# A change to a kernel

A Trainium2 kernel in Tile. Each change is traced through the code before it is run; then its result is given, and at the end why.

## The inputs

From the reference program:

~~~python
kernel_name = 'mk_cond_resid_d1_seqx_r2_0a40cd'
_drawn_inputs = setup_inputs
def setup_inputs(seed: int=0):
    np.random.seed(seed)
    _w = jnp.asarray
    def _rec_inputs():
        import jax
        import jax.numpy as jnp
        _rk = jax.random.key(seed)
        x = -0.000125 + 0.9999 * jax.random.normal(jax.random.fold_in(_rk, 1), (8, 512, 512), jnp.float32)
        _lenS = 512 - jax.random.randint(jax.random.fold_in(_rk, 7), (8,), 0, max(1, 512 // 4) + 1, jnp.int32)
        _lenS2 = 512 - jax.random.randint(jax.random.fold_in(_rk, 8), (8,), 0, max(1, 512 // 4) + 1, jnp.int32)
        cond_1024 = -0.00493535 + 1.00056 * jax.random.normal(jax.random.fold_in(_rk, 11), (8, 512), jnp.float32)
        return (x, cond_1024)
    x, cond_1024 = _rec_inputs()
    def _L0_cond_setup():
        import jax, jax.numpy as jnp
        import numpy as np
        INPUT_DIM = 512
        LATENT_DIM = 512
        key = jax.random.key(seed)
        ks = jax.random.split(key, 8)
        B, T = (64, 256)
        concat_dim = INPUT_DIM + LATENT_DIM
        s = lambda fan_in: 1.0 / np.sqrt(fan_in)
        return {'x': jax.random.normal(ks[0], (B, T, INPUT_DIM), dtype=jnp.float32), 'h0': jax.random.normal(ks[1], (B, LATENT_DIM), dtype=jnp.float32), 'w_W': jax.random.uniform(ks[2], (concat_dim, 2 * LATENT_DIM), jnp.float32, -s(concat_dim), s(concat_dim)), 'w_b': jax.random.uniform(ks[3], (2 * LATENT_DIM,), jnp.float32, -s(concat_dim), s(concat_dim)), 'wx_W': jax.random.uniform(ks[4], (INPUT_DIM, LATENT_DIM), jnp.float32, -s(INPUT_DIM), s(INPUT_DIM)), 'wx_b': jax.random.uniform(ks[5], (LATENT_DIM,), jnp.float32, -s(INPUT_DIM), s(INPUT_DIM)), 'wh_W': jax.random.uniform(ks[6], (LATENT_DIM, LATENT_DIM), jnp.float32, -s(LATENT_DIM), s(LATENT_DIM)), 'wh_b': jax.random.uniform(ks[7], (LATENT_DIM,), jnp.float32, -s(LATENT_DIM), s(LATENT_DIM))}
    _L0_cond_all = _L0_cond_setup()
    _L0_cond_in = {k: v for k, v in _L0_cond_all.items() if k in ('w_W', 'w_b', 'wx_W', 'wx_b', 'wh_W', 'wh_b')}
    del _L0_cond_all
    return {'x': x, 'cond_1024': cond_1024, 'L0_cond_w_W': _L0_cond_in['w_W'], 'L0_cond_w_b': _L0_cond_in['w_b'], 'L0_cond_wx_W': _L0_cond_in['wx_W'], 'L0_cond_wx_b': _L0_cond_in['wx_b'], 'L0_cond_wh_W': _L0_cond_in['wh_W'], 'L0_cond_wh_b': _L0_cond_in['wh_b']}
def setup_inputs(seed=0):
    import zlib
    import numpy as np
    out = dict(_drawn_inputs(seed))
    spreads = {}
    factors = {'L0_cond_w_b': 25.789, 'L0_cond_wx_b': 2.765, 'L0_cond_wh_b': 5.617}
    for name, (base, spread) in spreads.items():
        noise = np.random.default_rng([zlib.crc32(name.encode()), seed]).standard_normal(out[name].shape)
        drawn = base * np.exp(spread * noise) if base else spread * noise
        out[name] = jnp.asarray(drawn.astype(out[name].dtype))
    for name, factor in factors.items():
        out[name] = (out[name] * factor).astype(out[name].dtype)
    return out
~~~

## The kernel

This version passes the check below.

~~~python
from contextlib import ExitStack
import concourse.bass as bass
import concourse.tile as tile
from concourse import mybir
from concourse._compat import with_exitstack
F32 = mybir.dt.float32
BF16 = mybir.dt.bfloat16
AF = mybir.ActivationFunctionType
ALU = mybir.AluOpType
PSUM = bass.MemoryType.PSUM
P = 128
NQ = 4
GS = 4
B = 8
HU = 64
DVE_FILL = 23
IDLE = 4
LAST = 4
SYNC = mybir.DependencyInfo(mybir.DependencyClass.Sync, mybir.DependencyReason.DATA)
ORDER = "A0 A1 A2 A3 D0 D1 D2 D3 H2 H3"
FIRST = "A0 x A1 x A2 x A3 D0 D1 D2 D3 H0 H1 H2 H3"
BANKS = {"A": 256, "D": 128, "H": 64}
HALF = 192
WIDE = 384
SUMS = ((2,), (2,), (2, 1), (2, 1), (1,), (1, 3), (3,), (3, 3))
Q01, Q23 = slice(0, 64), slice(64, 128)
COLS = slice(64, 448)
SC = slice(128, 512)
XP = {"A": slice(0, 256), "X": slice(256, 384), "D": slice(384, 512), "H": slice(512, 576)}
@with_exitstack
def tile_cond_rnn_residual(
    ctx: ExitStack,
    tc: tile.TileContext,
    x: bass.AP,
    xh: bass.AP,
    wx_d: bass.AP,
    wa_d: bass.AP,
    wd_d: bass.AP,
    wd3_d: bass.AP,
    bias_d: bass.AP,
    out: bass.AP,
    TC: int,
):
    nc = tc.nc
    NCH = x.shape[0]
    T = NCH * TC
    NG = T // GS
    const = ctx.enter_context(tc.tile_pool(name="const", bufs=1))
    xin_p = ctx.enter_context(tc.tile_pool(name="xin", bufs=4))
    out_p = ctx.enter_context(tc.tile_pool(name="outp", bufs=3))
    work = ctx.enter_context(tc.tile_pool(name="work", bufs=4))
    psum = ctx.enter_context(tc.tile_pool(name="psum", bufs=1, space=PSUM))
    xins = {}
    NX = NQ * TC * B // 2
    head = const.tile([P, NX + NQ * B], F32, name="head")
    nc.scalar.dma_start(out=head, in_=xh)
    hin = head[:, NX:].rearrange("p (k b) -> p k b", k=NQ)
    def load_x(c, half=slice(0, 2)):
        if c < NCH:
            if c not in xins:
                xins[c] = xin_p.tile([P, 2, NQ, TC * B // 2], F32, tag="xin", name=f"xin_{c}")
            nc.sync.dma_start(
                out=xins[c][:, half], in_=x[c].rearrange("p (e k n) -> p e k n", e=2, k=NQ)[:, half]
            )
    def x_of(c, k, t, n):
        e, t = divmod(t, TC // 2)
        if c == 0 and e == 0:
            first = head[:, :NX].rearrange("p (k n) -> p k n", k=NQ)
            return first[:, k, t * B : (t + n) * B]
        return xins[c][:, e, k, t * B : (t + n) * B]
    rows4 = const.tile([P, 512], F32, name="rows4")
    nc.vector.memset(rows4, 0.0)
    nc.scalar.dma_start(out=rows4[0:128:32], in_=bias_d)
    wx = const.tile([P, NQ, NQ, 384], F32, name="wx")
    for k in range(NQ):
        nc.sync.dma_start(out=wx[:, k], in_=wx_d[k])
    wa = const.tile([P, NQ, NQ, 256], F32, name="wa")
    for k in range(NQ):
        nc.sync.dma_start(out=wa[:, k], in_=wa_d[k])
    wd = const.tile([P, NQ, NQ, 128], F32, name="wd")
    nc.sync.dma_start(out=wd[:, :3], in_=wd_d)
    nc.sync.dma_start(out=wd[:, 3], in_=wd3_d)
    load_x(0, 1)
    def pair(n, name, rows, slots):
        return const.tile([P, 2, rows, slots], F32, name=name).rearrange("p c n s -> p n c s")
    NH = 2 * GS
    hT = [[pair(n, f"hT{n}{i}", 32, 3) for i in range(NH)] for n in "AB"]
    md0 = [[pair(n, f"md0{n}{i}", 32, m) for i in range(2)] for n, m in (("A", 2), ("B", 3))]
    md1 = [[pair(n, f"md1{n}{i}", 32, m) for i in range(2)] for n, m in (("A", 2), ("B", 3))]
    hd0 = [[pair(n, f"hd0{n}{i}", B, 3) for i in range(2)] for n in "AB"]
    zeros = const.tile([P, 512], F32, name="zeros")
    nc.vector.memset(zeros, 0.0)
    none = const.tile([P, 128], BF16, name="none")
    nc.vector.memset(none, 0.0)
    ones = const.tile([P, NQ, 32], F32, name="ones")
    nc.vector.memset(ones, 0.0)
    for j in range(NQ):
        nc.vector.memset(ones[32 * j : 32 * j + 1, j], 1.0)
    nc.scalar.activation(const.tile([P, 1], F32, name="table"), zeros[:, :1], AF.Sigmoid)
    for n, t_ in enumerate(hd0[0] + hd0[1] + md0[0] + md0[1] + hT[0] + hT[1] + md1[1]):
        (nc.vector if n < DVE_FILL else nc.gpsimd).memset(t_, 0.0)
    for t_ in md0[1]:
        nc.gpsimd.memset(t_[:, :, :, 1], 1.0)
    for t_ in hd0[0] + hd0[1]:
        nc.gpsimd.memset(t_[:, :, :, 1], -1.0)
    idle = const.tile([P, IDLE], F32, name="idle")
    tw = [const.tile([P, 2, 2, WIDE], F32, name=f"tw{n}") for n in range(4)]
    sx = [[const.tile([P, 2, GS * B], F32, name=f"sx{n}{q}") for q in range(2)] for n in range(4)]
    step_bias = const.tile([P, HALF], F32, name="stepbias")
    xs = [const.tile([P, 576], F32, name=f"xs{n}") for n in range(2)]
    u2 = const.tile([P, WIDE], F32, name="u2")
    u3 = const.tile([P, WIDE], F32, name="u3")
    both = const.tile([P, WIDE], F32, name="both")
    def state(hf, i, slot=2):
        s = i % GS
        return hT[hf][i % NH][:, B * s : B * s + B, :, slot]
    ctx.enter_context(tc.manual_schedule())
    banks = [
        {n: psum.tile([P, w], F32, name=f"{n}{q}") for n, w in BANKS.items()}
        for q in range(2)
    ]
    xps = [psum.tile([P, 512], F32, name=f"xp{q}") for q in range(2)]
    def mm(out_, lhsT, rhs, start=False):
        nc.tensor.matmul(
            out_, lhsT, rhs, start=start, stop=False, skip_group_check=True
        )
    for t_ in list(banks[0].values()) + list(banks[1].values()):
        mm(t_, none, none[:, :1].broadcast_to([P, t_.shape[1]]), start=True)
    def warm():
        mm(xps[1], zeros[:, :128], zeros)
    mm(xps[1], zeros[:, :128], zeros, start=True)
    warm()
    mm(xps[0], ones.rearrange("p j m -> p (j m)"), rows4, start=True)
    bias = const.tile([P, 512], F32, name="bias")
    nc.vector.tensor_copy(bias, xps[0])
    for t_ in xs:
        nc.gpsimd.memset(t_[:, :64], 0.0)
        nc.gpsimd.tensor_copy(t_[:, 64:128], bias[:, :64])
        nc.gpsimd.tensor_copy(t_[:, 512:], bias[:, 448:])
    for hf in range(2):
        for slot in (0, 2):
            nc.vector.tensor_copy(
                state(hf, 0, slot), hin[:, 2 * hf : 2 * hf + 2].rearrange("p c b -> p b c")
            )
    written = {}
    def act(key, out_, in_, func, **kw):
        inst = nc.scalar.activation(out_, in_, func, **kw).ins
        if key in written:
            tc.declare_no_dep(inst, written[key], reason="ordered through VectorE")
        written[key] = inst
        return inst
    def seed(g):
        nc.scalar.copy(xps[g % 2][:, COLS], bias[:, COLS])
    def prefill(g):
        c, t0 = divmod(g * GS, TC)
        for k in range(NQ):
            for j in range(NQ):
                mm(
                    xps[g % 2][32 * j : 32 * j + 32, 64:448],
                    x_of(c, k, t0, GS),
                    wx[:, k, j, :],
                )
            yield
    def prefill_two():
        yield from prefill(2)
        yield from prefill(3)
    def source(g, c0, c1):
        return xs[g % 2][:, c0:c1] if g else xps[0][:, c0 - 64 : c1 - 64]
    def spread(g, names):
        for n in names:
            skip = 64 if n == "A" and not g else 0
            nc.scalar.copy(banks[g % 2][n][:, skip:], source(g, XP[n].start + skip, XP[n].stop))
    def turn_x(g, e):
        c0 = XP["X"].start + 32 * e
        nc.vector.transpose(md1[e // 2][g % 2][:, :, e % 2, 1 + e // 2], source(g, c0, c0 + 32))
    def wx_of(kh, nh):
        return wx[:, 2 * kh : 2 * kh + 2, 2 * nh : 2 * nh + 2]
    def x_half(o, n, kh):
        return x_of(o // 2, slice(2 * kh, 2 * kh + 2), 8 * (o % 2) + GS * n, GS)
    def weight_sum(n, k=slice(0, 2), j=slice(0, 2)):
        a, b = [
            (wx_of(0, 1), wx_of(0, 0)),
            (wx_of(1, 1), tw[0]),
            (wx_of(1, 1), wx_of(0, 1)),
            (wx_of(1, 0), tw[1]),
        ][n]
        at = (slice(0, P), k, j)
        nc.vector.tensor_tensor(tw[n][at], a[at], b[at], ALU.subtract)
    def x_sum(o, n):
        t_ = [q[o % 2] for q in sx]
        a, b, op = [
            (x_half(o, 1, 0), x_half(o, 1, 1), ALU.add),
            (t_[0], x_half(o, 0, 0), ALU.subtract),
            (x_half(o, 0, 0), x_half(o, 1, 0), ALU.subtract),
            (x_half(o, 0, 1), t_[1], ALU.subtract),
        ][n]
        nc.gpsimd.tensor_tensor(t_[n], a, b, op)
    def products(o):
        t_ = [q[o % 2] for q in sx]
        p1 = (0, x_half(o, 0, 0), wx_of(0, 0))
        p2 = (0, x_half(o, 0, 1), wx_of(1, 0))
        p3 = (0, t_[3], wx_of(1, 1))
        p4 = (1, x_half(o, 1, 1), tw[3])
        p6 = (0, t_[1], tw[1])
        p7 = (1, t_[2], tw[2])
        def pair(left, right, k, c0=0, c1=WIDE):
            for j in range(NQ):
                bank, lhs, rhs = left if j < 2 else right
                mm(
                    xps[bank][32 * j : 32 * j + 32, COLS.start + c0 : COLS.start + c1],
                    lhs[:, k],
                    rhs[:, k, j % 2, c0:c1],
                    start=right is p7 and k == 0 and j >= 2,
                )
        def shared(k):
            for j in range(NQ):
                c0 = HALF * (1 - j // 2)
                mm(
                    xps[j // 2][32 * j : 32 * j + 32, COLS.start : COLS.start + HALF],
                    t_[0][:, k],
                    tw[0][:, k, j % 2, c0 : c0 + HALF],
                )
        pair(p1, p7, 0)
        yield
        pair(p1, p7, 1)
        yield
        pair(p2, p6, 0)
        yield
        pair(p2, p6, 1)
        yield
        pair(p4, p3, 0, 0, 288)
        yield
        pair(p4, p3, 0, 288)
        shared(0)
        yield
        shared(1)
        pair(p4, p3, 1, 0, 96)
        yield
        pair(p4, p3, 1, 96)
        yield
    def take(it, n=None):
        while n is None or n > 0:
            if next(it, it) is it:
                return
            n = None if n is None else n - 1
    def x_side():
        for o in range(2, NG // 2):
            yield from products(o)
    seed(1)
    take(prefill(0))
    warm()
    later = x_side()
    first = {1: prefill(1), 2: prefill_two()}
    weight_sum(0)
    spread(0, "HDA")
    for e in range(NQ):
        turn_x(0, e)
    pool_done = {}
    summed = []
    for i in range(T):
        g, s = divmod(i, GS)
        c, t = divmod(i, TC)
        ps = banks[g % 2]
        if t == 0 and c > 0:
            load_x(c + 3)
        if t == 0:
            ot = out_p.tile([P, TC, NQ, B], F32, tag="ot", name=f"ot_{c}")
        for n in (ORDER if i else FIRST).split():
            if n == "x":
                take(first[1], 1)
                continue
            bank, k = n[0], int(n[1])
            hs = hT[k // 2][i % NH][:, :, k % 2, 2]
            to, w_ = {
                "A": (ps["A"], wa) if k < 2 else (ps["A"][:, 64:], wa[:, :, :, 64:]),
                "D": (ps["D"], wd),
                "H": (ps["H"], wa[:, :, :, :64]),
            }[bank]
            if bank == "A" and i == 0:
                to, w_ = xps[0][:, :HALF], wa[:, :, :, 64:]
            for j in range(NQ):
                mm(to[32 * j : 32 * j + 32, :], hs, w_[:, k, j])
        if 1 <= i < 4:
            take(first[2], 2 if i == 3 else 3)
        else:
            take(later if i else first[1], 1)
        rows = slice(B * s, B * s + B)
        def scan(c_, out_, d0, d1):
            return nc.vector.tensor_tensor_scan(
                *[t_[:, :, c_].rearrange("p n c s -> p (n c s)") for t_ in (out_, d0, d1)],
                0.0,
                ALU.mult,
                ALU.add,
            ).ins
        pa = ps["A"][:, HU:] if i else xps[0][:, :HALF]
        raw = {
            "h": (pa[:, :HU], ps["H"]),
            "z": (pa[:, HU : 2 * HU], ps["D"][:, :HU]),
            "r": (pa[:, 2 * HU :], ps["D"][:, HU:]),
        }
        def turned(n, hf):
            t_ = work.tile([P, 2, 32], F32, tag=f"t{n}{hf}", name=f"t{n}{hf}_{i}")
            inst = nc.vector.transpose(t_.rearrange("p c n -> p (c n)"), raw[n][hf]).ins
            return t_[:, :, rows], inst
        r_done = [None, None]
        h_done = [None, None]
        def turn_r(hf):
            tr, _ = turned("r", hf)
            r_done[hf] = act(
                ("r", hf, g % 2, s),
                md0[hf][g % 2][:, rows, :, 1 + hf].rearrange("p n c -> p c n"),
                tr,
                AF.Sigmoid,
            )
        def turn_h(hf):
            inst = nc.vector.transpose(
                md1[hf][g % 2][:, :, :, hf].rearrange("p n c -> p c n"), raw["h"][hf]
            ).ins
            h_done[hf] = inst
            if hf == 0 and i + 1 - NH in pool_done:
                tc.add_manual_dep(inst, pool_done[i + 1 - NH].name, SYNC)
        def turn_z(hf):
            tz, _ = turned("z", hf)
            inst = nc.vector.memset(idle[:, IDLE - 2 + hf : IDLE - 1 + hf], 0.0).ins
            tc.add_manual_dep(inst, h_done[hf].name, SYNC)
            act(
                ("zc", hf, i % 2),
                hd0[hf][i % 2][:, :, :, 2].rearrange("p n c -> p c n"),
                tz,
                AF.Sigmoid,
                scale=-1.0,
            )
        def turn_part():
            nc.vector.transpose(md1[1][g % 2][:, :, :, 0].rearrange("p n c -> p c n"), ps["A"][:, :HU])
        ms = [
            work.tile([P, 2, B, 2 + hf], F32, tag=f"m{hf}", name=f"m{hf}_{i}").rearrange("p c n s -> p n c s")
            for hf in range(2)
        ]
        def memory(hf, q):
            c_ = slice(q, q + 1)
            scan(c_, ms[hf], md0[hf][g % 2][:, rows], md1[hf][g % 2][:, rows])
            act(("n", hf, q, i % NH), state(hf, i, 1)[:, :, c_], ms[hf][:, :, c_, 1 + hf], AF.Tanh)
        def update(hf, q):
            s1 = (i + 1) % GS
            new = hT[hf][(i + 1) % NH][:, B * s1 : B * s1 + B]
            return scan(slice(q, q + 1), new, hd0[hf][i % 2], hT[hf][i % NH][:, rows])
        turn_r(0)
        turn_h(0)
        turn_z(0)
        memory(0, 0)
        memory(0, 1)
        if i:
            turn_part()
        turn_r(1)
        update(0, 0)
        turn_h(1)
        turn_z(1)
        if i == 0:
            seed(2)
        memory(1, 0)
        update(0, 1)
        if i == T - 1:
            nc.gpsimd.tensor_tensor(
                ot[:, t, :2, :].rearrange("p c n -> p n c"),
                x_of(c, slice(0, 2), t, 1).rearrange("p c n -> p n c"),
                state(0, T),
                ALU.add,
            )
        memory(1, 1)
        update(1, 0)
        update(1, 1)
        for hf in range(2):
            act(("h", hf, (i + 1) % NH), state(hf, i + 1, 0), state(hf, i + 1), AF.Copy)
        if i < 3:
            load_x(i + 1)
        o, u = divmod(i, 2 * GS)
        nxt, two = o + 1 < NG // 2, o + 2 < NG // 2
        if i == 0:
            nc.scalar.copy(xs[1][:, SC], xps[1][:, COLS])
            spread(1, "H")
            turn_x(1, 0)
        add_ = nc.vector.tensor_tensor
        if u == 3 and o and nxt:
            add_(xs[0][Q23, SC], xps[0][Q23, COLS], both[Q23], ALU.add)
        elif u == 7 and two:
            nc.vector.tensor_copy(xs[0][Q01, SC], xps[0][Q01, COLS])
        elif u == 0 and o and nxt:
            add_(u3[Q23], xps[1][Q23, COLS], u2[Q23], ALU.add)
        ahead = 2 * o + (1 if u < 3 else 2 if u < 7 else 3)
        if ahead < NG:
            turn_x(ahead, (u + 1) % GS)
        lo = slice(COLS.start, COLS.start + HALF)
        if u == 0:
            spread(2 * o + 1, "D")
            if o and nxt:
                nc.scalar.copy(xps[0][Q01, lo], step_bias[Q01])
                nc.scalar.copy(xps[1][Q23, lo], step_bias[Q23])
        elif u == 1:
            spread(2 * o + 1, "A")
            if o == 0:
                seed(3)
        elif u == 2:
            if o == 0:
                nc.scalar.copy(xs[0][:, SC], xps[0][:, COLS])
            elif nxt:
                nc.scalar.copy(both[Q23, HALF:], xps[0][Q01, lo])
                nc.vector.tensor_copy(both[Q23, :HALF], xps[1][Q23, lo])
            if two:
                nc.scalar.copy(xps[0][Q01, COLS], bias[Q01, COLS])
        elif u == 3:
            if o == 0:
                nc.scalar.copy(xs[1][:, SC], xps[1][:, COLS])
            if two:
                x_sum(o + 2, 2)
        elif u == 4 and nxt:
            if o:
                add_(xs[1][Q01, SC], xps[1][Q01, COLS], u3[Q23], ALU.add)
            spread(2 * o + 2, "A")
            if two:
                x_sum(o + 2, 0)
        elif u == 5 and nxt:
            if o:
                add_(xs[1][Q23, SC], u3[Q23], both[Q23], ALU.add)
            if two:
                nc.scalar.copy(xps[0][Q23, COLS], xps[0][Q01, COLS])
                x_sum(o + 2, 1)
            spread(2 * o + 2, "D")
        elif u == 6 and nxt:
            spread(2 * o + 2, "H")
            if two:
                nc.vector.memset(xps[1][Q01, COLS], 0.0)
                x_sum(o + 2, 3)
        elif u == 7 and nxt:
            if two:
                nc.scalar.copy(u2[Q23], xps[0][Q23, COLS])
            spread(2 * o + 3, "H")
        if i < len(SUMS):
            for n in SUMS[i]:
                weight_sum(n, *divmod(summed.count(n), 2))
                summed.append(n)
        if i == 4:
            for to, c_ in ((Q01, slice(256, 448)), (Q23, slice(64, 256))):
                nc.vector.tensor_tensor(step_bias[to], bias[Q23, c_], bias[Q01, c_], ALU.subtract)
        for n in range(IDLE - 2):
            nc.vector.memset(idle[:, n : n + 1], 0.0)
        def add(hf, engine):
            return engine.tensor_tensor(
                ot[:, t, 2 * hf : 2 * hf + 2, :].rearrange("p c n -> p n c"),
                x_of(c, slice(2 * hf, 2 * hf + 2), t, 1).rearrange("p c n -> p n c"),
                state(hf, i + 1),
                ALU.add,
            ).ins
        def store(t0):
            n = NQ * B
            nc.sync.dma_start(
                out=out[c][:, n * t0 : n * (t + 1)],
                in_=ot[:, t0 : t + 1].rearrange("p t k b -> p (t k b)"),
            )
        if i == T - 1:
            add(1, nc.vector)
            store(TC - LAST)
            continue
        for hf in (1, 0):
            pool_done[i + 1] = add(hf, nc.gpsimd)
        if c == NCH - 1:
            if t == TC - LAST - 1:
                store(0)
        elif t == TC - 1:
            store(0)
            xins.pop(c)
_OUTS = [((8, 512, 512), "float32")]
def kernel(**inputs):
    import numpy as _np
    import concourse.bacc as _bacc
    import concourse.tile as _tile
    from concourse import mybir as _mybir
    from concourse.bass_utils import run_bass_kernel_spmd as _run
    f = {k: _np.ascontiguousarray(v) for k, v in inputs.items()}
    x = f["x"]
    Bn, T, D = x.shape
    TC = 16
    NCH = T // TC
    c_ = _np.ascontiguousarray
    def units(a):
        a = a.reshape((4, 4, 32) + a.shape[1:])
        a = _np.moveaxis(a, 1, 2)
        return a.reshape((128, 4) + a.shape[3:])
    w, wxm, whm = f["L0_cond_w_W"], f["L0_cond_wx_W"], f["L0_cond_wh_W"]
    wb_, wxb, whb = f["L0_cond_w_b"], f["L0_cond_wx_b"], f["L0_cond_wh_b"]
    def quads(a):
        return a.reshape(-1, 4, 128)
    def cat(*parts):
        return _np.concatenate([quads(a)[:, :, u] for a, u in parts], 2)
    half_a, half_b, both = slice(0, 64), slice(64, 128), slice(0, 128)
    r, z = w[:, :512], w[:, 512:]
    def chunks(a):
        return c_(units(a).swapaxes(0, 1))
    wx_d = chunks(cat((z[:D], half_a), (r[:D], half_a), (wxm, both), (z[:D], half_b), (r[:D], half_b)))
    wa_d = chunks(cat((whm, half_b), (whm, half_a), (z[D:], half_a), (r[D:], half_a)))
    wd = units(cat((z[D:], half_b), (r[D:], half_b)))
    wd_d, wd3_d = c_(wd[:, :3]), c_(wd[:, 3])
    rb, zb = wb_[:512], wb_[512:]
    bias_d = c_(
        cat((whb, half_a), (zb, half_a), (rb, half_a), (wxb, both), (zb, half_b), (rb, half_b), (whb, half_b))[0]
    )
    xd = units(_np.moveaxis(x, 2, 0))
    xd = xd.reshape(128, 4, Bn, NCH, 2, TC // 2).transpose(3, 0, 4, 1, 5, 2)
    xd = c_(xd).reshape(NCH, 128, 4 * TC * Bn)
    h0 = units(f["cond_1024"].T).reshape(128, 4 * Bn)
    xh_d = c_(_np.concatenate([xd[0, :, : 2 * TC * Bn], h0], 1))
    nc = _bacc.Bacc("TRN2", target_bir_lowering=False, num_devices=1)
    arrays, args = {}, []
    for name, a in (
        ("x", xd), ("xh", xh_d), ("wx", wx_d), ("wa", wa_d), ("wd", wd_d), ("wd3", wd3_d), ("bias", bias_d),
    ):
        arrays[f"in_{name}_dram"] = a
        args.append(
            nc.dram_tensor(f"in_{name}_dram", a.shape, _mybir.dt.from_np(a.dtype), kind="ExternalInput").ap()
        )
    args.append(nc.dram_tensor("out_0_dram", xd.shape, _mybir.dt.float32, kind="ExternalOutput").ap())
    with _tile.TileContext(nc) as tc:
        tile_cond_rnn_residual(tc, *args, TC)
    o = _run(nc, [arrays], core_ids=[0]).results[0]["out_0_dram"]
    o = o.reshape(NCH, 4, 32, TC, 4, Bn).transpose(5, 0, 3, 1, 4, 2)
    return c_(o).reshape(Bn, T, D)
~~~

## The check

Each version is built for the chip and then run in the instruction-level simulator with its race detector on. The run must end, and the outputs must be finite and agree with the reference within bounds. A version can fail by a data race, a semaphore race, a deadlock, NaN or inf, wrong values, a read of memory that it has not written, or a refusal by the build. The simulator fills memory that was never written with NaN and refuses most reads of bytes that still belong to an earlier tile. Tile gives a tile its slot at its first write; tiles of one tag take their slots in the order in which the code first writes them, while other ready work may be reordered; a deadlock over slots is found when the kernel is built. The race detector takes semaphore waits and drains, with what follows from them, as order. Queue order serves between TensorE's matmuls and transposes, except in the row-tile case below; on another engine it does not order a compute instruction's write after an earlier compute instruction's read, whatever the distance. It also counts as data races, when nothing orders them, two engines on one PSUM bank and 32-partition quadrant, reads included; two matmuls from different row tiles of one tiling mode into one bank and quadrant; and two Pool instructions in which different Q7 cores both read or both write the same 16 partitions, the cores being counted from each operand's start partition. A wait on an engine's compute instruction covers its earlier compute instructions. Most reads of SBUF or PSUM bytes last written under another tensor's name are refused, padding included.

## Change 1, to the kernel above

~~~diff
--- before.py
+++ after.py
@@ -210,7 +210,7 @@
                     xps[bank][32 * j : 32 * j + 32, COLS.start + c0 : COLS.start + c1],
                     lhs[:, k],
                     rhs[:, k, j % 2, c0:c1],
-                    start=right is p7 and k == 0 and j >= 2,
+                    start=right is p7 and k == 0 and c0 == 0 and j >= 2,
                 )
         def shared(k):
             for j in range(NQ):
@@ -220,24 +220,28 @@
                     t_[0][:, k],
                     tw[0][:, k, j % 2, c0 : c0 + HALF],
                 )
-        pair(p1, p7, 0)
-        yield
-        pair(p1, p7, 1)
+        pair(p1, p7, 0, 0, 128)
+        if o > 2:
+            yield
+        pair(p1, p7, 0, 128)
+        pair(p1, p7, 1, 0, 64)
+        yield
+        pair(p1, p7, 1, 64)
         yield
         pair(p2, p6, 0)
         yield
         pair(p2, p6, 1)
         yield
-        pair(p4, p3, 0, 0, 288)
-        yield
-        pair(p4, p3, 0, 288)
+        pair(p4, p3, 0, 0, 320)
+        yield
+        pair(p4, p3, 0, 320)
         shared(0)
+        pair(p4, p3, 1, 0, 64)
         yield
         shared(1)
-        pair(p4, p3, 1, 0, 96)
-        yield
-        pair(p4, p3, 1, 96)
-        yield
+        pair(p4, p3, 1, 64, 192)
+        yield
+        pair(p4, p3, 1, 192)
     def take(it, n=None):
         while n is None or n > 0:
             if next(it, it) is it:
~~~

### Trace

1. Hunks in order.
 - The `start` flag in `pair` gains `c0 == 0`. It touches `xps[1]`, partitions 64-127.
 - p1/p7 is cut by columns: k=0 into 0:128 and 128:384, k=1 into 0:64 and 64:384. A `yield` after the first piece exists only for `o > 2`. It touches `xps[0]` Q01, `xps[1]` Q23, `sx[2]` and `tw[2]`.
 - p4/p3 k=0 is cut at 320 instead of 288.
 - p4/p3 k=1 is cut at 64 and 192 instead of 96, and its 0:64 part moves before the yield ahead of `shared(1)`.
 - The last `yield` of `products` is removed. No semaphore, pool tag or tile shape changes.

2. Do the columns still cover 0:384 exactly once? p1/p7 k=0: 0:128 + 128:384. k=1: 0:64 + 64:384. p4/p3 k=0: 0:320 + 320:384. k=1: 0:64, 64:192, 192:384. All are complete, and the widest output is 384 columns from column 64, ending at 448, inside one 512-column bank.

3. Does the narrower `start` keep the accumulation right? `start` is now true for k=0, c0=0, j=2 and 3 only. It clears the bits of `xps[1]` over the written quadrant. The Trainium skill (PSUM page) says a clear covers the whole 2 KiB bank on that quadrant, and a later matmul without it overwrites where the bit is clear. The piece 128:384 therefore overwrites, then k=1 adds. Had `c0 == 0` been missing, the second piece would have cleared the bits of columns 0:128 before k=1 added there. The new term closes that.

4. Which step takes which segment? `if 1 <= i < 4: take(first[2], ...)`, else `take(later if i else first[1], 1)`. So `later` is advanced once per step from i=4.
 Original `products(2)` had 8 yields, taken at i=4..11, and `products(3)` began at i=12.
 New `products(2)`, with `o > 2` false:
 - i=4: k=0 whole, k=1 0:64.
 - i=5: k=1 64:384.
 - i=6 and i=7: p2/p6.
 - i=8: p4/p3 k=0 0:320.
 - i=9: 320:384, `shared(0)`, k=1 0:64.
 - i=10: `shared(1)`, k=1 64:192.
 - i=11: k=1 192:384, then the generator ends with no yield.
 `yield from` falls through to `products(3)` within the same `next`. There `pair(p1, p7, 0, 0, 128)` is emitted, and the `o > 2` yield stops it. So the first piece of block 3 is issued at i=11.

5. Are block 2's inputs ready? Its p7 needs `sx[2][0]`, written by `x_sum(2, 2)` at i=3 (u=3). It also needs `tw[2]`, whose four parts come from `SUMS` at i=0,1,2,3, so the new k=1 piece at i=4 has its weights. `tw[1]` is finished at i=5 and read from i=6. `tw[3]` is finished at i=7 and read from i=8. These all precede their readers.

6. Is the PSUM free for block 3's piece at i=11? `xps[0]` Q01 was read into `both[Q23, HALF:]` and reseeded with `bias` at i=10 (u=2, `two` true). `xps[1]` Q23 was read into `both[Q23, :HALF]` at i=10. Block 2's remaining pieces at i=11 go to `xps[1]` Q01 (p4) and `xps[0]` Q23 (p3), which are other quadrants. The clear from p7 with `start` reaches only Q23 of bank 1, so p4's partial sums keep their bits. PSUM placement holds.

7. Are the SBUF operands of that piece ready? The left operand is `x_half(3, 0, 0)`, which is chunk 1, loaded by `load_x(1)` at i=0. The right operand is `p7 = (1, t_[2], tw[2])`, with `t_ = [q[o % 2] for q in sx]`, so for o=3 it reads `sx[2][1][:, 0]`. Who writes it? Only `x_sum(o, 2)`, through `nc.gpsimd.tensor_tensor(t_[n], a, b, op)`. The calls with n=2 sit under `elif u == 3: ... if two: x_sum(o + 2, 2)`.
 - i=3: o=0, `x_sum(2, 2)` writes `sx[2][0]`.
 - i=11: o=1, `x_sum(3, 2)` writes `sx[2][1]`, for the first time.
 In the body of i=11, `take(later, 1)` stands right after the A/D/H matmuls, far above the `u == 3` branch. The matmul read of `sx[2][1]` is emitted before the only write of that tile. In the old code that read came at i=12, one step after the write.

8. Could some initialisation cover it? The memset lists hold `hd0`, `md0`, `hT`, `md1`, `zeros`, `none`, `ones` and `idle`, but not `sx`. The `sx` tiles are plain `const.tile` allocations, each with its own name. `tc.manual_schedule()` is entered before the loop. Dependencies follow the traced order, so the later write can only be ordered behind this read as a write-after-read. Nothing makes the read wait for data.

9. A middle trip: at i=19 the piece for o=4 reads `sx[2][0]`, while `x_sum(4, 2)` comes later in i=19. It gets block 2's difference, which would be finite but wrong in columns 0:128 of P7. The last trip of `later` repeats this. These come after the i=11 fault.

10. Remaining places. The copy at u=5, `xps[0][Q23, COLS]` from Q01, needs p1 complete and p2 not begun. For block 3, i=12 issues k=0 128:384 and k=1 0:64, i=13 issues k=1 64:384, and p2 starts at i=14, so that holds. `both` at u=2 needs `shared(1)`, issued at i=10, which holds. The u=3 read of `xps[0]` Q23 and the u=4 read of `xps[1]` Q01 follow the last p4/p3 piece of i=11.

11. Weighing. The certain and earliest fault is the read of `sx[2][1]` at i=11, before anything has written that tile. It is independent of timing. If bytes were delivered they would be the NaN fill, which would enter `xps[1]` Q23 and later `u3` and `xs[1]`. The root failure is the never-written read, expected to be reported as such, with NaN as the second reading. The stale values from o=4 on rank behind it.

Verdict before the run: it reads memory that it has not written, or goes out of bounds (chance of passing: 3 in 100).

### Result

The version read memory that it had not written, or went out of bounds.

~~~text
RuntimeError: Attempt to read data for sbuf tensor sx21_172 (id: 54) accessed memory that's uninitialized
~~~

## Trying a fix

Step 7 found this fault: `sx21_172` (id 54) carries the name `sx21`, thus `sx[2][1]`. The same move also cures step 9's stale reads. The difference must be emitted one step earlier, at `u == 2`, so that block 3's early first piece can stay at i=11.

~~~diff
--- before.py
+++ after.py
@@ -412,9 +412,8 @@
             if two:
                 nc.scalar.copy(xps[0][Q01, COLS], bias[Q01, COLS])
+                x_sum(o + 2, 2)
         elif u == 3:
             if o == 0:
                 nc.scalar.copy(xs[1][:, SC], xps[1][:, COLS])
-            if two:
-                x_sum(o + 2, 2)
         elif u == 4 and nxt:
             if o:
~~~

`x_sum(3, 2)` now stands at i=10 and `x_sum(4, 2)` at i=18, each before its matmul at i=11 and i=19. The inputs are loaded by then: `load_x(1)` stands at i=0, `load_x(2)` at i=1. The overwritten `sx[2][0]` was last read at i=5. The remaining risk is a second fault in the split accumulation with its narrower `start`; the column and quadrant counts speak against it. Chance of passing: 88 in 100.

The patched version passed the check.

The run confirms that emitting the sum at `u == 2` cures the fault, and that the split accumulation hid no second one in the simulator; the patched version was not run on a chip. The change is kept whole. "The difference must be emitted one step earlier" is too strong: a call above `take(later if i else first[1], 1)` in the same step would also precede the read. Block 2's sum, already in time at i=3, moves to i=2 without need.

## Why change 1 failed

The rule, from the message, is that most reads of a tile need a write of that tile before them, this matmul's among them; in this code the traced order decides that. Before the change, block 2's final `yield` held block 3 back until i=12, after its sum. By the code a chip would be harmed (not run): the piece takes whatever the tile holds, and from block 4 on it takes the difference from two blocks earlier.

The trace in hindsight. The verdict before the run was right. Steps 4 and 7 decided it. One small slip stands in step 8, "The memset lists hold `hd0`, `md0`, `hT`, `md1`": the list holds only `md1[1]`, not `md1[0]`; nothing rests on it. Step 7's "the only write of that tile" is also loose: `x_sum(5, 2)` and later odd blocks write `sx[2][1]` too, and the write at i=11 is the first. The second fault, in step 9, was never reached by a run. The patched version does not have it, since `x_sum(4, 2)` moves to i=18. The pass also settles, for the simulator, the PSUM doubts of steps 3, 6 and 10, whose lines it keeps.

To carry over. When yields are added, removed or moved in a generator advanced once per loop step, recount the step at which each piece is emitted, the first pieces of later blocks included. Then check that every operand of a piece that now comes earlier has been written by an earlier line of the traced order, both on each buffer's first use and on its reuse.
